# A change to a kernel

A Trainium2 kernel in raw Bass. Each change is traced through the code before it is run; then its result is given, and at the end why.

## The inputs

The reference program's inputs, by name, type and shape:

~~~text
x: float32 [12500, 256]
src: int32 [200000]
dst: int32 [200000]
edge_attr_3: float32 [200000, 3]
L0_gnn_W: float32 [256, 256]
L0_gnn_a_src: float32 [8, 32]
L0_gnn_a_dst: float32 [8, 32]
L0_gnn_edge_W: float32 [256, 3]
L0_gnn_edge_b: float32 [256]
L0_gnn_bias: float32 [256]
L0_mix_Wqkv: float32 [768, 256]
L0_mix_ln1_g: float32 [256]
L0_mix_ln1_b: float32 [256]
L0_mix_W1: float32 [256, 256]
L0_mix_b1: float32 [256]
L0_mix_W2: float32 [256, 256]
L0_mix_b2: float32 [256]
L0_mix_ln2_g: float32 [256]
L0_mix_ln2_b: float32 [256]
L0_ffn_Wr: float32 [256, 8]
L0_ffn_br: float32 [8]
L0_ffn_W1: float32 [8, 256, 512]
L0_ffn_b1: float32 [8, 512]
L0_ffn_W2: float32 [8, 512, 256]
L0_ffn_b2: float32 [8, 256]
L0_ffn_gamma: float32 [256]
L0_ffn_beta: float32 [256]
~~~

## The kernel

This version passes the check below. Parts that the changes do not touch are left out, as marked.

~~~python
import concourse.bass as bass
from concourse import mybir
from contextlib import ExitStack
F32 = mybir.dt.float32
I32 = mybir.dt.int32
I16 = mybir.dt.int16
U8 = mybir.dt.uint8
U32 = mybir.dt.uint32
BF16 = mybir.dt.bfloat16
ALU = mybir.AluOpType
ACT = mybir.ActivationFunctionType
AX = mybir.AxisListType
P = 128
N = 12500
C = 256
H = 8
D = C // H
KC = C // P
NW = -(-N // P)
# ... lines 20 to 26 left out
CE = TC * P
GT = 4
# ... lines 29 to 42 left out
BL = 7
NB = NW // BL
# ... lines 45 to 60 left out
def since(s, n):
    return not isinstance(s, int) or s >= n
class Link:
    def __init__(self, eng, sem, s=0, each=0):
        self.eng, self.sem, self.base, self.each, self.n = eng, sem, s * each, each, 0
    def __call__(self, ins):
        ins.then_inc(self.sem, 1)
        self.n += 1
        assert not self.each or self.n <= self.each, (self.n, self.each)
        self.eng.wait_ge(self.sem, self.base + self.n)
class Phase:
# ... lines 72 to 78 left out
    def sb(self, name, shape, dt=F32):
        return self.ctx.enter_context(self.nc.sbuf_tensor(f"{self.name}_{name}", shape, dt))
    def ps(self, name, shape, dt=F32):
        return self.ctx.enter_context(self.nc.psum_tensor(f"{self.name}_{name}", shape, dt))
    def sem(self, name):
        s = self.ctx.enter_context(self.nc.semaphore(f"{self.name}_{name}"))
        self.nums.append(s)
        return s
# ... lines 87 to 92 left out
    def sems(self, name, n):
        return [self.sem(f"{name}{k}") for k in range(n)]
def rows(dram, i, n=P):
    return dram[bass.ds(i * n, n), :]
def prepare(nc, t, r, ph):
# ... lines 98 to 106 left out
    with Phase(nc, "prep") as f:
# ... lines 108 to 116 left out
        wa = f.ps("wa", [P, KC, 2 * H])
# ... lines 118 to 129 left out
        acc = f.ps("acc", [P, 2, 512])
# ... lines 131 to 150 left out
        (w_in, fold_in, steps_in, tabs_in, hi_s, rest_s, mid_s, lo_s, out_s, diag_s, wa_s, wall_s, link_s, begun_s, acc_s,
         start_s, loc_s, at_s, xloc_s, laid_w0, laid_num, laid, tables_in) = (f.sem(s) for s in (
             "w_in", "fold_in", "steps_in", "tabs_in", "hi", "rest", "mid", "lo", "out", "diag", "wa", "wall", "link", "begun",
# ... lines 154 to 157 left out
        def _(sp):
            eaT = t["eaT"].rearrange("f (a l) -> (f a) l", a=A)
            sp.dma_start(w[:, :], t["ew"]).then_inc(w_in, 16)
# ... lines 161 to 167 left out
            sp.dma_start(firsts[:, :], t["first"].broadcast_to([NX, groups])).then_inc(tabs_in, 16)
            sp.dma_start(lasts[:, :], t["final"].broadcast_to([NX, groups])).then_inc(tabs_in, 16)
            sp.dma_start(r.headsel[:, :], t["c_headsel"]).then_inc(fold_in, 16)
# ... lines 171 to 174 left out
            sp.dma_start(r.ident[:, :], t["c_ident"]).then_inc(fold_in, 16)
            sp.dma_start(r.jrow[:, :], t["c_jrow"]).then_inc(fold_in, 16)
            sp.dma_start(r.valid[:, :], t["c_valid"]).then_inc(fold_in, 16)
# ... lines 178 to 196 left out
        def _(act):
            act.wait_ge(w_in, 16)
            nc.scalar.copy(ws[:, 0, :], w[:, :]).then_inc(hi_s, 1)
            for h in range(2):
                act.wait_ge(x_in[h], 16)
                nc.scalar.copy(xs[:, 0, cols(h)], x[:, cols(h)]).then_inc(hi_s, 1)
            act.wait_ge(rest_s, 1)
            nc.scalar.copy(ws[:, 1, :], w1[:, :]).then_inc(mid_s, 1)
            for h in range(2):
                act.wait_ge(rest_s, 2 + h)
                nc.scalar.copy(xs[:, 1, cols(h)], x1[:, cols(h)]).then_inc(mid_s, 1)
# ... lines 208 to 224 left out
        def _(dve):
            V = nc.vector
            link = Link(dve, link_s)
# ... lines 228 to 236 left out
            V.tensor_tensor(w1[:, :], w[:, :], ws[:, 0, :], ALU.subtract).then_inc(rest_s, 1)
            for h in range(2):
                dve.wait_ge(hi_s, 2 + h)
                V.tensor_tensor(x1[:, cols(h)], x[:, cols(h)], xs[:, 0, cols(h)], ALU.subtract).then_inc(rest_s, 1)
            dve.wait_ge(fold_in, 8 * 16)
            for k in range(KC):
                for side in range(2):
                    V.tensor_scalar(a_diag[:, k, side, :], r.headsel[:, k * H:(k + 1) * H], a_col[:, k, side:side + 1], None,
# ... lines 245 to 266 left out
            link(V.tensor_tensor(loc[:, :, :], drow[:, :, :], w0f[:, :, None].broadcast_to([NW, G, W]), ALU.subtract))
# ... lines 268 to 305 left out
class Stats:
# ... lines 307 to 323 left out
        dve.sem_inc(hold, 1)
        for b in range(self.n):
            last = self.nc.vector.bn_aggr(self.mv[:, u, b, :], self.st[:, u, b, :])
        last.then_inc(var_s, 1)
    def pool_close(self, link, u, power, rstd_s):
        v = self.tmp[:, u, 0, :]
        link(self.nc.gpsimd.tensor_tensor(v, self.mv[:, u, :, 1], power[:, 1, :], ALU.add))
        self.nc.gpsimd.tensor_tensor(self.rstd[:, u, :], v, power[:, 0, :], ALU.pow).then_inc(rstd_s, 1)
    def mean(self, u, b):
        return self.mv[:, u, b, 0:1]
    def scale(self, u, b):
        return self.rstd[:, u, b:b + 1]
def block_rows(dram, i):
    return dram[bass.ds(i * (BL * P), BL * P), :].rearrange("(b p) n -> p b n", p=P)
def node_pass(nc, t, r):
# ... lines 339 to 345 stand in the diff
        q = f.sb("q", [P, 2, BL, C])
        xnT = f.sb("xnT", [P, 2, KC * P])
# ... lines 348 to 369 stand in the diff
        @block.sync
        def _(sp):
            sp.dma_start(off[:, 0, :], t["be2"].broadcast_to([P, C])).then_inc(off_in, 16)
            sp.dma_start(off[:, 1, :], t["bias"].broadcast_to([P, C])).then_inc(off_in, 16)
            for u in range(2):
                sp.dma_start(x[:, u, :, :], block_rows(t["x"], u)).then_inc(x_in[u], 16)
            sp.dma_start(wqkv[:, :, :], t["wqkvT"].rearrange("(k p) n -> p k n", p=P)).then_inc(w_in, 16)
            sp.dma_start(r.headmask[:, :], t["c_headmask"]).then_inc(w_in, 16)
            def body(i, u, turn):
# ... lines 379 to 385 stand in the diff
                sp.dma_start(block_rows(t["d_hw"], i),
                             hsp[:, u, :, :, :].rearrange("p b a c -> p b (a c)")).then_inc(stored[u], 16)
                sp.dma_start(block_rows(t["d_h"], i), h[:, u, :, H:H + CX]).then_inc(stored[u], 16)
                sp.dma_start(t["d_q"][:, bass.ds(i * (BL * C), BL * C)],
                             q[:, u, :, :].rearrange("p b c -> p (b c)")).then_inc(stored[u], 16)
            run(sp, NB, 2, body)
            for u in range(2):
                sp.wait_ge(x_in[u], 16 * (NB // 2 + 1))
                sp.wait_ge(stored[u], 80 * (NB // 2))
# ... lines 395 to 404 stand in the diff
                for b in range(BL):
                    last = stats.take(u, b, x[:, u, b, :])
# ... lines 407 to 422 stand in the diff
                for b in range(BL):
                    m = i * BL + b
                    if b < BL - 2:
                        normal(m + 2, u, b + 2)
                    elif more:
                        if since(i, 1) and b == BL - 2:
                            dve.wait_ge(stored[1 - u], (turn + u) * 80)
                        normal(m + 2, 1 - u, b + 2 - BL, i + 2 if b == BL - 2 else None)
                    leave(m, (u * BL + b) % 2, u, b)
                    if b == 2 and more:
                        statistics(i + 1, 1 - u, turn + u, Link(dve, link_s, i + 1, 1))
            statistics(0, 0, 0, Link(dve, link_s, 0, 1))
            normal(0, 0, 0, 1)
# ... lines 436 to 444 stand in the diff
            pool.wait_ge(off_in, 32)
            nc.gpsimd.tensor_tensor(off[:, 0, :], off[:, 0, :], off[:, 1, :], ALU.add).then_inc(off_s, 1)
            nc.gpsimd.memset(r.power[:, 0, :], -0.5).then_inc(off_s, 1)
            nc.gpsimd.memset(r.power[:, 1, :], LN_EPS).then_inc(off_s, 1)
            pool.wait_ge(off_s, 3)
            def close(i, u):
                pool.wait_ge(var_s, i + 1)
                stats.pool_close(Link(pool, pool_link, i, 1), u, r.power, rstd_s)
            def body(i, u, turn):
                pool.wait_ge(x_in[u], turn * 16 + 16)
                if since(i, 2):
                    pool.wait_ge(stored[u], turn * 80)
                pool.sem_inc(r.pool_hold, 1)
                for b in range(BL):
                    nc.gpsimd.tensor_tensor(xb[:, u, b, :], x[:, u, b, :], off[:, 0, :], ALU.add).then_inc(xb_s, 1)
                    m, w = i * BL + b, (u * BL + b) % 2
                    pool.wait_ge(h_hi_s, m + 1)
                    pool.sem_inc(r.pool_hold, 1)
                    if since(m, 2):
                        pool.wait_ge(h_lo_s, m - 1)
                        pool.sem_inc(r.pool_hold, 1)
                    nc.gpsimd.tensor_tensor(rest[:, w, :], h[:, u, b, 0:C + H], hsp[:, u, b, 0, :],
                                            ALU.subtract).then_inc(rest_s, 1)
                    if since(m, 1):
                        last_part(m - 1, 1 - w, u if b else 1 - u, (b - 1) % BL)
                    if b == 3 and (not isinstance(i, int) or i < NB - 1):
                        close(i + 1, 1 - u)
            def last_part(m, w, u, b):
                pool.wait_ge(h_mid_s, m + 1)
                pool.sem_inc(r.pool_hold, 1)
                nc.gpsimd.tensor_tensor(hsp[:, u, b, 2, :], rest[:, w, :], hsp[:, u, b, 1, :],
                                        ALU.subtract).then_inc(h_lo_s, 1)
            close(0, 0)
            run(pool, NB, 2, body, tail=1)
            last_part(NW - 1, (NW - 1) % 2, (NB - 1) % 2, BL - 1)
        @block.scalar
        def _(act):
            def turned(m, w):
                act.wait_ge(xT_s, m + 1)
                nc.scalar.copy(xnT[:, w, :], p_t[:, w, :]).then_inc(xTc_s, 1)
            def body(i, u, turn):
                for b in range(BL):
                    m, w = i * BL + b, (u * BL + b) % 2
                    if not isinstance(i, int) or m + 1 < NW:
# ... lines 489 to 497 stand in the diff
                        act.wait_ge(stored[u], turn * 80)
                    nc.scalar.copy(hsp[:, u, b, 0, :], h[:, u, b, 0:C + H]).then_inc(h_hi_s, 1)
                    if since(m, 1):
                        middle(m - 1, 1 - w, u if b else 1 - u, (b - 1) % BL)
            def middle(m, w, u, b):
                act.wait_ge(rest_s, m + 1)
                nc.scalar.copy(hsp[:, u, b, 1, :], rest[:, w, :]).then_inc(h_mid_s, 1)
# ... lines 505 to 516 stand in the diff
                if since(m, 1):
                    pe.wait_ge(xTc_s, m)
                for c in range(KC):
                    last = nc.tensor.transpose(p_t[:, w, c * P:(c + 1) * P], xn[:, u, b, c * P:(c + 1) * P],
                                               r.ident[:, :])
                last.then_inc(xT_s, 1)
            def products(m, w):
                pe.wait_ge(xTc_s, m + 1)
                if since(m, 2):
                    pe.wait_ge(h_s, m - 1)
                    pe.wait_ge(k_s, m - 1)
                for c in range(KC):
# ... lines 529 to 546 stand in the diff
                for b in range(BL):
                    m, w = i * BL + b, (u * BL + b) % 2
                    if b < BL - 1:
                        turn_tile(m + 1, 1 - w, u, b + 1)
                    elif not isinstance(i, int) or i < NB - 1:
# ... lines 552 to 565 stand in the diff
    EARLY = 4
    LATE = {b: [] for b in range(BL)}
    for j in range(BL):
        LATE[2 + j * (BL - 2) // BL].append(j)
    with Phase(nc, "mix") as f:
        con = f.sb("con", [P, 2 * KC * C + 4 * C + 3 * KC])
        w1 = con[:, 0:KC * C].rearrange("p (k n) -> p k n", k=KC)
        w2 = con[:, KC * C:2 * KC * C].rearrange("p (k n) -> p k n", k=KC)
        vec = con[:, 2 * KC * C:2 * KC * C + 4 * C].rearrange("p (k n) -> p k n", k=4)
        b1 = con[:, 2 * KC * C + 4 * C:2 * KC * C + 4 * C + KC]
        col = con[:, 2 * KC * C + 4 * C + KC:2 * KC * C + 4 * C + 3 * KC].rearrange("p (k n) -> p k n", k=2)
        ones = f.sb("ones", [3, P], BF16)
        brow = f.sb("brow", [3, C], BF16)
        q = f.sb("q", [P, 2, BL, C])
        xn = f.sb("xn", [P, 2, BL, C])
# ... lines 581 to 591 left out
        rest = x1T[0:3, :, :]
        off = hT.rearrange("p a k n -> p (a k n)").bitcast(BF16)[0:3, 0:3 * C].rearrange("p (a n) -> p a n", a=3)
        stats1, stats2 = Stats(nc, f, "one"), Stats(nc, f, "two")
        p_t = f.ps("p_t", [P, 2, 512])
        p_x = f.ps("p_x", [P, 2, 512])
        p_h = f.ps("p_h", [P, 2, 512])
        p_y = f.ps("p_y", [P, 2, 512])
        qxn_in, x_in, stored = f.sems("qxn_in", 2), f.sems("x_in", 2), f.sems("stored", 2)
        (w_in, t_s, a_s, yx_s, x1_s, xT_s, xTc_s, h_s, hT_s, y_s, o_s, gn_s, sum2_s, norm2_s, a_link, st1_link,
         st2_link, var1_s, rstd1_s, var2_s, rstd2_s, pool_link, be1_s, ready) = (
             f.sem(s) for s in (
                 "w_in", "t", "a", "yx", "x1", "xT", "xTc", "h", "hT", "y", "o", "gn", "sum2", "norm2", "a_link",
                 "st1_link", "st2_link", "var1", "rstd1", "var2", "rstd2", "pool_link", "be1",
                 "ready"))
        off_link, as_s = f.sem("off_link"), f.sem("as")
# ... lines 607 to 611 left out
        def exists(i, b, d):
            return not isinstance(i, int) or i * BL + b + d < NW
        @block.sync
        def _(sp):
            def load(i, u):
                sp.dma_start(q[:, u, :, :].rearrange("p b c -> p (b c)"),
                             t["d_q"][:, bass.ds(i * (BL * C), BL * C)]).then_inc(qxn_in[u], 16)
                sp.dma_start(xn[:, u, :, :], block_rows(t["d_xn"], i)).then_inc(qxn_in[u], 16)
            def body(i, u, turn):
                if not isinstance(i, int) or i + 2 < NB:
                    sp.wait_ge(yx_s, i * BL + BL)
                    load(i + 2, u)
                if since(i, 2):
                    sp.wait_ge(o_s, i * BL - BL)
                    sp.dma_start(block_rows(t["d_x1"], i - 2), o[:, u, :, :]).then_inc(stored[u], 16)
                sp.dma_start(x[:, u, :, :], block_rows(t["d_xb"], i)).then_inc(x_in[u], 16)
                if since(i, 1):
                    for k in landed(1 - u):
                        spill(turn - 1 + u, k)
                        if not isinstance(i, int) or i < NB - 1:
# ... lines 632 to 642 left out
            sp.dma_start(con[:, :], t["mix_con"]).then_inc(w_in, 16)
# ... lines 644 to 648 left out
            for i in range(NB - 2, NB):
                sp.wait_ge(o_s, i * BL + BL)
                sp.dma_start(block_rows(t["d_x1"], i), o[:, i % 2, :, :]).then_inc(stored[i % 2], 16)
            for u in range(2):
                sp.wait_ge(qxn_in[u], 32 * (NB // 2))
                sp.wait_ge(x_in[u], 16 * (NB // 2))
                sp.wait_ge(stored[u], 16 * (NB // 2))
# ... lines 656 to 659 left out
        def _(dve):
            dve.wait_ge(w_in, 16)
# ... lines 662 to 667 left out
            link(nc.vector.tensor_tensor(rest[:, 0, :], vec[0:3, 1, :], vec[0:3, 3, :], ALU.add))
            link(nc.vector.tensor_copy(off[:, 0, :], rest[:, 0, :]))
            link(nc.vector.tensor_tensor(rest[:, 1, :], rest[:, 0, :], off[:, 0, :], ALU.subtract))
            link(nc.vector.tensor_copy(off[:, 1, :], rest[:, 1, :]))
            link(nc.vector.tensor_tensor(off[:, 2, :], rest[:, 1, :], off[:, 1, :], ALU.subtract))
            link(nc.vector.tensor_scalar(brow[:, :], off[:, 0, :], r.ident[0:3, 0:1], None, ALU.mult))
            link(nc.vector.scalar_tensor_tensor(brow[:, :], off[:, 1, :], r.ident[0:3, 1:2], brow[:, :], ALU.mult, ALU.add))
            nc.vector.scalar_tensor_tensor(brow[:, :], off[:, 2, :], r.ident[0:3, 2:3], brow[:, :], ALU.mult,
                                           ALU.add).then_inc(ready, 1)
            def attend(n, w, u, b):
                link = Link(dve, a_link, n, 2)
                dve.wait_ge(t_s, n + 1)
                pt = p_t[:, w, 0:KC * (P + HC)].rearrange("p (c n) -> p c n", c=KC)
# ... lines 681 to 683 left out
                for c in range(KC):
                    last = nc.vector.tensor_tensor(y4[:, c, :, :], pt[:, c, 0:P].rearrange("p (h d) -> p h d", h=HC),
                                                   z[:, w, c, :, None].broadcast_to([P, HC, D]), ALU.mult)
                last.then_inc(a_s, 1)
            def add_xn(n, u, b, turn):
# ... lines 689 to 692 left out
                nc.vector.tensor_tensor(y[:, u, b, :], y[:, u, b, :], xn[:, u, b, :], ALU.add).then_inc(yx_s, 1)
# ... lines 694 to 698 left out
            def normal1(n, u, b, i):
                if b == 0:
                    dve.wait_ge(rstd1_s, i + 1)
                nc.vector.tensor_scalar(x1[:, b, :], y[:, u, b, :], stats1.mean(u, b), stats1.scale(u, b),
# ... lines 703 to 717 left out
            def normal2(n, u, b, blocks):
                if b == 0:
                    dve.wait_ge(var2_s, blocks)
                nc.vector.scalar_tensor_tensor(o[:, u, b, :], o[:, u, b, :], stats2.mean(u, b), vec[:, 2, :],
                                               ALU.subtract, ALU.mult).then_inc(norm2_s, 1)
            def finish(n, u, b, blocks, arrived):
# ... lines 724 to 728 left out
                nc.vector.scalar_tensor_tensor(o[:, u, b, :], o[:, u, b, :], stats2.scale(u, b), x[:, u, b, :],
                                               ALU.mult, ALU.add).then_inc(o_s, 1)
            def body(i, u, turn):
                for b in range(BL):
# ... lines 733 to 736 left out
                    if since(m, 2):
                        v, a, w = at(i, u, b, 2 * BL - 2)
                        if a == 0 and since(i, 2):
                            dve.wait_ge(stored[v], turn * 16)
# ... lines 741 to 780 left out
        def _(pool):
# ... lines 782 to 795 left out
            def close(stats, var_s, rstd_s, n, i, u):
                pool.wait_ge(var_s, i + 1)
                stats.pool_close(Link(pool, pool_link, n, 1), u, r.power, rstd_s)
            def body(i, u, turn):
                for b in range(BL):
# ... lines 801 to 804 left out
                    if b == 4 and (not isinstance(i, int) or i + 1 < NB):
# ... lines 806 to 812 left out
        def _(act):
            act.wait_ge(ready, 3 + KC)
            def turned(n, w):
                act.wait_ge(xT_s, n + 1)
                nc.scalar.copy(x1T[:, w, :], p_x[:, w, 0:C]).then_inc(xTc_s, 1)
            def body(i, u, turn):
                for b in range(BL):
# ... lines 820 to 822 left out
                    act.wait_ge(h_s, m + 1)
# ... lines 824 to 833 left out
            def origin(turn, k):
                act.wait_ge(gat[k], turn * (16 * GG) + 16 * GG)
                nc.scalar.copy(asr[:, bass.ds((turn * GM + k) * (GG * H), GG * H)].rearrange("p (k h) -> p k h", h=H),
# ... lines 837 to 843 left out
        def _(pe):
            pe.wait_ge(w_in, 16)
# ... lines 846 to 851 left out
            def read(n, w, u, b, turn):
# ... lines 853 to 856 left out
                for c in range(KC):
                    last = nc.tensor.matmul(p_t[:, w, c * (P + HC):(c + 1) * (P + HC)], q[:, u, b, c * P:(c + 1) * P],
                                            r.kvbd[:, c, :], start=True, stop=True)
                last.then_inc(t_s, 1)
            def turn_tile(n, w, u, b):
                pe.wait_ge(x1_s, n + 1)
                for c in range(KC):
                    last = nc.tensor.transpose(p_x[:, w, c * P:(c + 1) * P], x1[:, b, c * P:(c + 1) * P],
                                               r.ident[:, :])
                last.then_inc(xT_s, 1)
            def inner(n, w):
                pe.wait_ge(xTc_s, n + 1)
# ... lines 869 to 872 left out
                last.then_inc(h_s, 1)
# ... lines 874 to 899 left out
def edge_scores(nc, t, r, ph, al, spare, asr):
# ... lines 901 to 909 left out
    with Phase(nc, "score") as f:
# ... lines 911 to 923 left out
        p_enc = f.ps("p_enc", [P, 2, 2 * C])
        p_hd = f.ps("p_hd", [P, 2, 2, 512])
        hw_in, dl_in, ea_in = f.sems("hw_in", BS), f.sems("dl_in", 2), f.sems("ea_in", 2)
        gat, kept, ring_in = r.score_gat, f.sems("kept", RB), f.sems("ring_in", RB)
        (w_in, mt_s, enc_s, hd_s, rel_s, pr_s, ad_s, as_s, red_s, add_s, wide_s, src_s) = (
            f.sem(s) for s in ("w_in", "mt", "enc", "hd", "rel", "pr", "ad", "as", "red", "add", "wide", "src"))
# ... lines 930 to 937 left out
        def _(sp):
# ... lines 939 to 942 left out
            sp.dma_start(ew[:, :], t["d_ew"]).then_inc(w_in, 16)
            def load(i, b):
                sp.dma_start(dl8[:, b, :], t["d_loc"][bass.ds(i, 1), :].broadcast_to([P, BW + W])).then_inc(dl_in[b], 16)
                thrice = lambda o, n: t["d_ea"][None, :, bass.ds(o, n)].broadcast_to([3, 3 * EF, n])
# ... lines 947 to 956 left out
            def body(i, u, turn):
# ... lines 958 to 962 left out
                if not isinstance(i, int) or i + 1 < NBL:
# ... lines 964 to 988 left out
        def _(dve):
# ... lines 990 to 1028 left out
            def body(i, u, turn):
                for n, m, v in units(i):
                    if n % XU == 0:
# ... lines 1032 to 1034 left out
                        elif not isinstance(i, int) or i + 1 < NBL:
# ... lines 1036 to 1057 left out
        def _(act):
# ... lines 1059 to 1063 left out
            def target(m, v):
                act.wait_ge(pr_s, m + 1)
                nc.scalar.copy(pr[:, v, :, :, D:D + 1].rearrange("p k h o -> p k (h o)"), p_hd[:, v, :, 0:H]).then_inc(ad_s, 1)
            def keep(g, q, turn):
                k = q % RB
                act.wait_ge(gat[k], (turn * (GU // RB) + q // RB) * (16 * GG) + 16 * GG)
                nc.scalar.copy(asr[:, bass.ds((g + NE) * (GG * H), GG * H)].rearrange("p (k h) -> p k h", h=H),
                               hg[:, k, :, C:CX]).then_inc(as_s, 1)
            def widen(i, u, turn, j):
# ... lines 1073 to 1078 left out
                nc.scalar.copy(dl[:, b, o:o + W], dl8[:, b, o:o + W]).then_inc(wide_s, 1)
            def body(i, u, turn):
                for n, m, v in units(i):
# ... lines 1082 to 1087 left out
                    if n >= UN - 3 and n % 2 and (not isinstance(i, int) or i + 1 < NBL):
# ... lines 1089 to 1097 left out
        def _(pe):
            pe.wait_ge(w_in, 16)
# ... lines 1100 to 1126 left out
def edge_softmax(nc, t, r, al, ex, a, row):
    cols = lambda b: slice(b * 2, b * 2 + 2) if isinstance(b, int) else bass.ds(b * 2, 2)
# ... lines 1129 to 1134 left out
    with Phase(nc, "soft") as f:
# ... lines 1136 to 1144 left out
        crow = r.kvbd[0:1, :, 0:P]
        carry = f.sb("carry", [P, 2])
        one = f.sb("one", [1, 1])
        p_a = f.ps("p_a", [P, 2, 512])
        p_e = f.ps("p_e", [P, 2, 512])
        p_row = f.ps("p_row", [1, 4, P])
        p_c = f.ps("p_c", [P, 2])
        dst_in = f.sems("dst_in", NPC)
        (slot_s, head_s, turned, got, pen_s, tail_s, flat_s, link_s, rows_s, row_ps, crow_s, carry_ps, diff_s, exp_s, back_s, kept_s) = (
            f.sem(s) for s in ("slot", "head", "turned", "got", "pen", "tail", "flat", "link", "rows", "row_ps", "crow", "carry_ps",
                               "diff", "exp", "back", "kept"))
        di = ex[:, 0:CE + 4].bitcast(I32)
# ... lines 1157 to 1165 left out
        def _(pe):
            def there(b, u, turn):
# ... lines 1168 to 1170 left out
                for k in range(2):
                    last = nc.tensor.transpose(p_a[:, u, k * P:(k + 1) * P], slot[:, u, k, :], r.ident[:, :])
# ... lines 1173 to 1175 left out
            for k in range(4):
                last = nc.tensor.transpose(p_row[:, k, :], ends[:, k:k + 1], r.ident[:, :])
            last.then_inc(row_ps, 1)
            pe.wait_ge(crow_s, 1)
            for k in range(2):
                last = nc.tensor.matmul(p_c[:, k:k + 1], crow[:, k, :], one[:, :], start=True, stop=True)
            last.then_inc(carry_ps, 1)
            def home(b, u, turn):
                pe.wait_ge(exp_s, b + 1)
# ... lines 1185 to 1192 left out
        def _(act):
            def there(b, u, turn):
                act.wait_ge(turned, b + 1)
                nc.scalar.copy(a[:, bass.ds(b * (2 * P), 2 * P)], p_a[:, u, 0:2 * P]).then_inc(got, 1)
            run(act, PAIRS, 2, there)
            act.wait_ge(flat_s, 4)
            nc.scalar.activation(tail[:, :], di[:, 1:CE + 1], ACT.Identity, bias=firstf[:, 1:2], scale=FAR).then_inc(tail_s, 1)
            act.wait_ge(rows_s, 4)
            for j in range(NPC):
                nc.scalar.activation(pen[:, j * PIECE:(j + 1) * PIECE], di[:, 1 + j * PIECE:1 + (j + 1) * PIECE], ACT.Identity,
                                     bias=firstf[:, 0:1], scale=-FAR).then_inc(head_s, 1)
# ... lines 1204 to 1207 left out
            for b in range(PAIRS):
# ... lines 1209 to 1212 left out
                nc.scalar.activation(w, w, ACT.Exp).then_inc(exp_s, 1)
# ... lines 1214 to 1271 left out
def edge_sums(nc, t, r, ph, ex, acc):
    with Phase(nc, "sum") as f:
# ... lines 1274 to 1276 left out
        mm = f.sb("mm", [P, 2, GT, P])
# ... lines 1278 to 1280 left out
        start_in = f.sem("start_in")
        dst_in, landed, x_s, den_s, m_s, o_s, acc_s = (
            f.sem(s) for s in ("dst_in", "landed", "x", "den", "m", "o", "acc"))
# ... lines 1284 to 1306 left out
        def _(dve):
# ... lines 1308 to 1315 left out
            def body(s, u, turn):
# ... lines 1317 to 1328 left out
                nc.vector.tensor_tensor(x[:, v, :, 0:C].rearrange("p k (h d) -> p k h d", h=H), rows_g,
                                        eg[:, :, :, None].broadcast_to([P, GT, H, D]), ALU.mult).then_inc(x_s, 1)
# ... lines 1331 to 1336 left out
        def _(act):
            def body(s, u, turn):
# ... lines 1339 to 1341 left out
                nc.scalar.copy(x[:, u % 2, :, C:CX],
                               ex[:, bass.ds(g * (GT * H), GT * H)].rearrange("p (k h) -> p k h", h=H)).then_inc(den_s, 1)
# ... lines 1344 to 1358 left out
def node_update(nc, t, r, acc, spare):
    with Phase(nc, "upd") as f:
# ... lines 1361 to 1365 left out
        stats = Stats(nc, f, "x2")
        zero = f.sb("zero", [P, P])
        p_x = f.ps("p_x", [P, 2, 512])
        p_m = f.ps("p_m", [P, KC])
        x1_in, stored = f.sems("x1_in", 2), f.sems("stored", 2)
        mul_s, x2_s, xf_s, xT_s, xTc_s, link_s, st_link, zero_s, mean_s, var_s, rstd_s, pool_link = (
            f.sem(s) for s in ("mul", "x2", "xf", "xT", "xTc", "link", "st_link", "zero", "mean", "var",
# ... lines 1373 to 1375 left out
        def _(sp):
            def load(i, u):
                sp.dma_start(x1[:, u, :, :], block_rows(t["d_x1"], i)).then_inc(x1_in[u], 16)
            def store(i, u):
                sp.wait_ge(xTc_s, i * BL + BL)
                sp.sem_inc(r.hold, 1)
                sp.dma_start(t["d_xfT"][:, :, bass.ds(i * (BL * P), BL * P)], xfT[:, u, :, :]).then_inc(stored[u], 16)
# ... lines 1383 to 1392 left out
            for u in range(2):
                sp.wait_ge(x1_in[u], 16 * (NB // 2))
                sp.wait_ge(stored[u], 16 * (NB // 2))
        @block.vector
        def _(dve):
            nc.vector.memset(zero[:, :], 0.0).then_inc(zero_s, 1)
# ... lines 1399 to 1414 left out
            def normal(i, u):
                dve.wait_ge(rstd_s, i + 1)
                if since(i, 2):
                    dve.wait_ge(xTc_s, i * BL - BL)
# ... lines 1419 to 1434 left out
            nc.vector.tensor_scalar(r.mean[:, :], p_m[:, :], 1.0 / N, None, ALU.mult).then_inc(zero_s, 1)
# ... lines 1436 to 1448 left out
        def _(act):
            def body(i, u, turn):
                for b in range(BL):
                    act.wait_ge(xT_s, i * BL + b + 1)
                    if b == 0 and since(i, 2):
                        act.wait_ge(stored[u], turn * 16)
                    nc.scalar.copy(xfT[:, u, :, b * P:(b + 1) * P],
                                   p_x[:, (u * BL + b) % 2, 0:C].rearrange("p (k n) -> p k n", k=KC)).then_inc(xTc_s, 1)
            run(act, NB, 2, body)
        @block.tensor
        def _(pe):
            pe.wait_ge(zero_s, 1)
            nc.tensor.matmul(p_m[:, :], zero[:, :], r.ident[:, 0:KC], start=True, stop=False, skip_group_check=True)
            def body(i, u, turn):
                for b in range(BL):
                    m, w = i * BL + b, (u * BL + b) % 2
                    pe.wait_ge(xf_s, m + 1)
                    if since(m, 2):
                        pe.wait_ge(xTc_s, m - 1)
# ... lines 1468 to 1473 left out
                    last.then_inc(xT_s, 1)
# ... lines 1475 to 1477 left out
def route(nc, t, r, q):
    with Phase(nc, "route") as f:
        wr = f.sb("wr", [P, KC, XP])
        row = lambda n, w=XP: f.sb(n, [1, w])
        br, io, lg, ex, rw, big, sc, eq, pick, r2 = (row(n) for n in ("br", "io", "lg", "ex", "rw", "big", "sc", "eq", "pick", "r2"))
        s1, idx, top, tw = row("s1", 2), row("idx", 2), row("top", 2), row("tw", 2)
        idx_i = f.sb("idx_i", [1, 2], I32)
        one = f.sb("one", [1, P])
# ... lines 1486 to 1489 left out
        w_in, e_in, l_s, x_s, a_s, i_s, tw_s, pw_s, link_s = (
            f.sem(s) for s in ("w_in", "e_in", "l", "x", "a", "i", "tw", "pw", "link"))
        block = f.block()
        @block.sync
        def _(sp):
            sp.dma_start(wr[:, :, :], t["wr"].rearrange("(k p) n -> p k n", p=P)).then_inc(w_in, 16)
            sp.dma_start(br[:, :], t["br"]).then_inc(w_in, 16)
            sp.dma_start(io[:, :], t["c_jrow"][0:1, 0:XP]).then_inc(w_in, 16)
            sp.wait_ge(i_s, 1)
            for k in range(2):
# ... lines 1500 to 1503 left out
                sp.dma_start(b2e[:, k, :], t["ffn_b2"][bass.ds(e, 1), :].broadcast_to([P, C])).then_inc(e_in, 16)
            sp.dma_start(q.g[:, :], t["ffn_g"].broadcast_to([P, C])).then_inc(e_in, 16)
            sp.dma_start(q.be[:, :], t["ffn_be"].broadcast_to([P, C])).then_inc(e_in, 16)
            sp.wait_ge(e_in, 10 * 16)
        @block.vector
        def _(dve):
# ... lines 1510 to 1512 left out
            def exp():
# ... lines 1514 to 1526 left out
            dve.wait_ge(w_in, 48)
# ... lines 1528 to 1559 left out
        def _(act):
            for n in range(3):
                act.wait_ge(x_s, n + 1)
                nc.scalar.activation(ex[:, :], lg[:, :], ACT.Exp).then_inc(a_s, 1)
        @block.tensor
        def _(pe):
            pe.wait_ge(w_in, 48)
# ... lines 1567 to 1570 left out
            nc.tensor.matmul(p_w[:, :], one[:, :], tw[:, :], start=True, stop=True).then_inc(pw_s, 1)
def experts(nc, t, r, q, acc, spare):
    B = 2
# ... lines 1574 to 1576 left out
    with Phase(nc, "ffn") as f:
        xT = f.sb("xT", [P, 2, KC, B * P])
# ... lines 1579 to 1581 left out
        stats = Stats(nc, f, "y", B)
# ... lines 1583 to 1585 left out
        stored = f.sems("stored", 2)
        f_s, h_s, y_s, sum_s, norm_s, o_s, xf_s, xfb_s, st_link, norm_link = (f.sem(s) for s in (
# ... lines 1588 to 1591 left out
        def _(sp):
            def load(i, u):
                sp.dma_start(xT[:, u, :, :], t["d_xfT"][:, :, bass.ds(i * (B * P), B * P)]).then_inc(xT_in[u], 16)
            def store(i, u):
                sp.wait_ge(o_s, i + 1)
                sp.dma_start(t["out"][bass.ds(i * (B * P), B * P), :].rearrange("(b p) n -> p b n", p=P),
                             o[:, u, :, :]).then_inc(stored[u], 16)
# ... lines 1599 to 1607 left out
            for u in range(2):
                n = (NF + 1 - u) // 2
                sp.wait_ge(xT_in[u], 16 * n)
                sp.wait_ge(stored[u], 16 * n)
        @block.tensor
        def _(pe):
            def down(i, u):
                if since(i, 2):
                    pe.wait_ge(sum_s, i * B - B)
                for b in range(B):
                    for j in range(J):
                        pe.wait_ge(h_s, i * J + j + 1) if b == 0 else None
# ... lines 1620 to 1622 left out
            def body(i, u, turn):
                pe.wait_ge(xT_in[u], turn * 16 + 16)
                for j in range(J):
                    if j >= 4 or since(i, 1):
                        pe.wait_ge(h_s, i * J + j - 3)
# ... lines 1628 to 1653 left out
        def _(act):
            def body(i, u, turn):
                if since(i, 2):
                    act.wait_ge(y_s, i - 1)
                for j in range(J):
                    act.wait_ge(f_s, i * J + j + 1)
                    nc.scalar.activation(hT[:, u, j, :], p_f[:, j % 4, 0:B * P], ACT.Gelu,
                                         bias=q.b1[:, j // FK, j % FK:j % FK + 1]).then_inc(h_s, 1)
            run(act, NF, 2, body)
        @block.vector
        def _(dve):
# ... lines 1665 to 1671 left out
            def finish(i, u, turn):
                dve.wait_ge(y_s, i + 1)
                dve.wait_ge(xfb_s, i * B + B)
                if since(i, 2):
                    dve.wait_ge(stored[u], turn * 16)
                for b in range(B):
                    last = nc.vector.tensor_tensor(o[:, u, b, :], p_y[:, u, b, :], xf[:, u, b, :], ALU.add)
                    last.then_inc(sum_s, 1)
                dve.wait_ge(sum_s, i * B + B)
# ... lines 1681 to 1699 left out
def gps_layer(nc, t):
    with Phase(nc, "all") as f:
        r = Tensors()
        r.ident, r.jrow, r.jcol = f.sb("ident", [P, P]), f.sb("jrow", [P, P]), f.sb("jcol", [P, 1])
        r.headsel, r.valid = f.sb("headsel", [P, KC * H]), f.sb("valid", [P, NW])
        r.hold, r.pool_hold = f.sem("hold"), f.sem("pool_hold")
        r.xrow_in, r.mix_gat, r.score_gat = f.sem("xrow_in"), f.sems("mix_gat", GM), f.sems("score_gat", RB)
        r.power = f.sb("power", [P, 2, BL])
        r.kvbd, r.mean = f.sb("kvbd", [P, KC, P + 4]), f.sb("mean", [P, KC])
        with Phase(nc, "edge") as g:
# ... lines 1710 to 1715 left out
                r.headmask = k.sb("headmask", [P, P])
                prepare(nc, t, r, steps)
                node_pass(nc, t, r)
            ex = g.sb("ex", [P, CE + 4])
# ... lines 1720 to 1802 left out
~~~

## The check

Each version is built for the chip and then run in the instruction-level simulator with its race detector on. The run must end, and the outputs must be finite and agree with the reference within bounds. A version can fail by a data race, a semaphore race, a deadlock, NaN or inf, wrong values, a read of memory that it has not written, or a refusal by the build. The simulator fills memory that was never written with NaN and refuses most reads of bytes that still belong to an earlier tile.

## Change 1, to the kernel above

~~~diff
--- before.py
+++ after.py
@@ -339,7 +339,7 @@
     with Phase(nc, "node") as f:
         wqkv = f.sb("wqkv", [P, KC, 3 * C])
         x = f.sb("x", [P, 2, BL, C])
-        xn = f.sb("xn", [P, 2, BL, C])
+        xn = f.sb("xn", [P, 2, BL, C + 1])
         h = f.sb("h", [P, 2, BL, C + 2 * H])
         hsp = f.sb("hsp", [P, 2, BL, 3, C + H], BF16)
         rest = f.sb("rest", [P, 2, C + H])
@@ -348,22 +348,23 @@
         neg = f.sb("neg", [P, 2, 2, C])
         ex = f.sb("ex", [P, 2, 2, C])
         k = f.sb("k", [P, 2, C])
-        v = f.sb("v", [P, 2, KC, P + 1])
+        kx = f.sb("kx", [P, KC, C])
+        kxT = f.sb("kxT", [P, KC, C])
         xb = f.sb("xb", [P, 2, BL, C])
         off = f.sb("off", [P, 2, C])
         zero = f.sb("zero", [P, P])
         stats = Stats(nc, f, "x")
         p_t = f.ps("p_t", [P, 2, C])
-        p_q = f.ps("p_q", [P, 2, 512])
+        p_qk = f.ps("p_qk", [P, 2, 2, C])
         p_h = f.ps("p_h", [P, 2, 512])
-        p_kv = f.ps("p_kv", [P, 2, 2, C])
-        p_sum = f.ps("p_sum", [P, KC, P + 1])
+        p_sum = f.ps("p_sum", [P, KC, 512])
+        p_vk = f.ps("p_vk", [P, KC, P])
         x_in = f.sems("x_in", 2)
         stored = f.sems("stored", 2)
-        (w_in, xn_s, xT_s, xTc_s, mm_s, h_s, h_hi_s, rest_s, h_mid_s, h_lo_s, neg_s, exp_s, k_s, v_s, kv_used, link_s, zero_s,
-         sum_s) = (f.sem(s) for s in (
-             "w_in", "xn", "xT", "xTc", "mm", "h", "h_hi", "rest", "h_mid", "h_lo", "neg", "exp", "k", "v", "kv_used",
-             "link", "zero", "sum"))
+        (w_in, xn_s, xT_s, xTc_s, mm_s, h_s, h_hi_s, rest_s, h_mid_s, h_lo_s, neg_s, exp_s, k_s, one_s, kv_used, link_s, zero_s,
+         sum_s, kx_s, kxT_s, kxTc_s, vk_s) = (f.sem(s) for s in (
+             "w_in", "xn", "xT", "xTc", "mm", "h", "h_hi", "rest", "h_mid", "h_lo", "neg", "exp", "k", "one", "kv_used",
+             "link", "zero", "sum", "kx", "kxT", "kxTc", "vk"))
         off_in, off_s, xb_s, var_s, rstd_s, pool_link = (
             f.sem(s) for s in ("off_in", "off", "xb", "var", "rstd", "pool_link"))
         block = f.block()
@@ -379,7 +380,7 @@
                 sp.wait_ge(xb_s, i * BL + BL)
                 sp.wait_ge(xn_s, i * BL + BL)
                 sp.dma_start(x[:, u, :, :], block_rows(t["x"], i + 2)).then_inc(x_in[u], 16)
-                sp.dma_start(block_rows(t["d_xn"], i), xn[:, u, :, :]).then_inc(stored[u], 16)
+                sp.dma_start(block_rows(t["d_xn"], i), xn[:, u, :, 0:C]).then_inc(stored[u], 16)
                 sp.dma_start(block_rows(t["d_xb"], i), xb[:, u, :, :]).then_inc(stored[u], 16)
                 sp.wait_ge(k_s, i * BL + BL)
                 sp.wait_ge(h_lo_s, i * BL + BL)
@@ -395,10 +396,14 @@
         @block.vector
         def _(dve):
             nc.vector.memset(zero[:, :], 0.0).then_inc(zero_s, 1)
+            nc.vector.memset(xn[:, :, :, C:C + 1], 1.0).then_inc(one_s, 1)
+            dve.wait_ge(one_s, 1)
             def normal(m, u, b, blocks=None):
                 if blocks is not None:
                     dve.wait_ge(rstd_s, blocks)
-                nc.vector.tensor_scalar(xn[:, u, b, :], x[:, u, b, :], stats.mean(u, b), stats.scale(u, b),
+                if isinstance(m, int) and m == NW - 1:
+                    nc.vector.tensor_copy(xn[:, u, b, C:C + 1], r.valid[:, m:m + 1])
+                nc.vector.tensor_scalar(xn[:, u, b, 0:C], x[:, u, b, :], stats.mean(u, b), stats.scale(u, b),
                                         ALU.subtract, ALU.mult).then_inc(xn_s, 1)
             def statistics(i, u, turn, link):
                 dve.wait_ge(x_in[u], turn * 16 + 16)
@@ -407,16 +412,14 @@
                 stats.hand_over(dve, link, r.hold, u, last, var_s)
             def leave(m, w, u, b):
                 dve.wait_ge(mm_s, m + 1)
-                nc.vector.tensor_scalar(neg[:, w, 0, :], p_kv[:, w, 0, :], 0.0, None, ALU.min)
-                nc.vector.tensor_scalar(neg[:, w, 1, :], p_q[:, w, 0:C], 0.0, None, ALU.min).then_inc(neg_s, 1)
+                nc.vector.tensor_scalar(neg[:, w, :, :], p_qk[:, w, :, :], 0.0, None, ALU.min).then_inc(neg_s, 1)
                 nc.vector.tensor_copy(h[:, u, b, :], p_h[:, w, 0:C + 2 * H]).then_inc(h_s, 1)
                 if since(m, 2):
                     dve.wait_ge(kv_used, m - 1)
-                nc.vector.tensor_copy(v[:, w, :, P], r.valid[:, bass.ds(m, 1)].broadcast_to([P, KC]))
                 dve.wait_ge(exp_s, m + 1)
-                nc.vector.scalar_tensor_tensor(q[:, u, b, :], p_q[:, w, 0:C], 0.0, ex[:, w, 1, :],
+                nc.vector.scalar_tensor_tensor(q[:, u, b, :], p_qk[:, w, 0, :], 0.0, ex[:, w, 0, :],
                                                ALU.max, ALU.add)
-                nc.vector.scalar_tensor_tensor(k[:, w, :], p_kv[:, w, 0, :], 0.0, ex[:, w, 0, :],
+                nc.vector.scalar_tensor_tensor(k[:, w, :], p_qk[:, w, 1, :], 0.0, ex[:, w, 1, :],
                                                ALU.max, ALU.add).then_inc(k_s, 1)
             def body(i, u, turn):
                 more = not isinstance(i, int) or i < NB - 1
@@ -436,9 +439,11 @@
             normal(1, 0, 1)
             run(dve, NB, 2, body, tail=1)
             dve.wait_ge(sum_s, 1)
+            nc.vector.tensor_copy(kx[:, :, :], p_sum[:, :, 0:C]).then_inc(kx_s, 1)
+            dve.wait_ge(vk_s, 1)
             for c in range(KC):
-                nc.vector.tensor_tensor(r.kvbd[:, c, 0:P], p_sum[:, c, 0:P], r.headmask[:, :], ALU.mult).then_inc(link_s, 1)
-                nc.vector.tensor_scalar(r.kvbd[:, c, P:P + 4], r.headsel[:, 0:4], p_sum[:, c, P:P + 1], None,
+                nc.vector.tensor_tensor(r.kvbd[:, c, 0:P], p_vk[:, c, :], r.headmask[:, :], ALU.mult).then_inc(link_s, 1)
+                nc.vector.tensor_scalar(r.kvbd[:, c, P:P + 4], r.headsel[:, 0:4], p_sum[:, c, C:C + 1], None,
                                         ALU.mult).then_inc(link_s, 1)
         @block.gpsimd
         def _(pool):
@@ -489,9 +494,7 @@
                         turned(m + 1, 1 - w)
                     act.wait_ge(neg_s, m + 1)
                     if since(m, 2):
-                        act.wait_ge(kv_used, m - 1)
-                    nc.scalar.copy(v[:, w, :, 0:P], p_kv[:, w, 1, :].rearrange("p (c n) -> p c n", c=KC)).then_inc(v_s, 1)
-                    act.wait_ge(v_s, m + 1)
+                        act.wait_ge(k_s, m - 1)
                     nc.scalar.activation(ex[:, w, :, :], neg[:, w, :, :], ACT.Exp).then_inc(exp_s, 1)
                     act.wait_ge(h_s, m + 1)
                     if since(i, 2) and b == 0:
@@ -505,12 +508,15 @@
             turned(0, 0)
             run(act, NB, 2, body, tail=1)
             middle(NW - 1, (NW - 1) % 2, (NB - 1) % 2, BL - 1)
+            act.wait_ge(kxT_s, KC)
+            for c in range(KC):
+                nc.scalar.copy(kxT[:, c, :], p_t[:, c, :]).then_inc(kxTc_s, 1)
         @block.tensor
         def _(pe):
             pe.wait_ge(w_in, 32)
             pe.wait_ge(zero_s, 1)
             for c in range(KC):
-                nc.tensor.matmul(p_sum[:, c, :], zero[:, :], wqkv[:, 0, 0:P + 1], start=(c == 0), stop=False,
+                nc.tensor.matmul(p_sum[:, c, 0:C + 1], zero[:, :], wqkv[:, 0, 0:C + 1], start=True, stop=False,
                                  skip_group_check=True)
             def turn_tile(m, w, u, b):
                 pe.wait_ge(xn_s, m + 1)
@@ -529,18 +535,17 @@
                     nc.tensor.matmul(p_h[:, w, 0:C + 2 * H], xnT[:, w, c * P:(c + 1) * P], r.wall[:, c, :],
                                      start=(c == 0), stop=(c == KC - 1))
                 for c in range(KC):
-                    nc.tensor.matmul(p_kv[:, w, :, :], xnT[:, w, c * P:(c + 1) * P], wqkv[:, c, C:3 * C],
+                    nc.tensor.matmul(p_qk[:, w, 1, :], xnT[:, w, c * P:(c + 1) * P], wqkv[:, c, C:2 * C],
                                      start=(c == 0), stop=(c == KC - 1))
                 for o in range(KC):
                     for c in range(KC):
-                        last = nc.tensor.matmul(p_q[:, w, o * P:(o + 1) * P], wqkv[:, c, o * P:(o + 1) * P],
+                        last = nc.tensor.matmul(p_qk[:, w, 0, o * P:(o + 1) * P], wqkv[:, c, o * P:(o + 1) * P],
                                                 xnT[:, w, c * P:(c + 1) * P], start=(c == 0), stop=(c == KC - 1))
                 last.then_inc(mm_s, 1)
-            def sums(m, w):
+            def sums(m, w, u, b):
                 pe.wait_ge(k_s, m + 1)
-                pe.wait_ge(v_s, m + 1)
                 for c in range(KC):
-                    last = nc.tensor.matmul(p_sum[:, c, :], k[:, w, c * P:(c + 1) * P], v[:, w, c, :],
+                    last = nc.tensor.matmul(p_sum[:, c, 0:C + 1], k[:, w, c * P:(c + 1) * P], xn[:, u, b, :],
                                             start=False, stop=False, skip_group_check=True)
                 last.then_inc(kv_used, 1)
             def body(i, u, turn):
@@ -552,14 +557,25 @@
                         turn_tile(m + 1, 1 - w, 1 - u, 0)
                     products(m, w)
                     if since(m, 1):
-                        sums(m - 1, 1 - w)
+                        sums(m - 1, 1 - w, u if b else 1 - u, (b - 1) % BL)
             turn_tile(0, 0, 0, 0)
             run(pe, NB, 2, body, tail=1)
-            sums(NW - 1, (NW - 1) % 2)
+            sums(NW - 1, (NW - 1) % 2, (NB - 1) % 2, BL - 1)
             for c in range(KC):
-                last = nc.tensor.matmul(p_sum[:, c, :], zero[:, :], wqkv[:, 0, 0:P + 1], start=False, stop=True,
+                last = nc.tensor.matmul(p_sum[:, c, 0:C + 1], zero[:, :], wqkv[:, 0, 0:C + 1], start=False, stop=True,
                                         skip_group_check=True)
             last.then_inc(sum_s, 1)
+            pe.wait_ge(kx_s, 1)
+            for c in range(KC):
+                for o in range(KC):
+                    last = nc.tensor.transpose(p_t[:, c, o * P:(o + 1) * P], kx[:, o, c * P:(c + 1) * P], r.ident[:, :])
+                last.then_inc(kxT_s, 1)
+            pe.wait_ge(kxTc_s, KC)
+            for o in range(KC):
+                for c in range(KC):
+                    last = nc.tensor.matmul(p_vk[:, o, :], kxT[:, c, o * P:(o + 1) * P], wqkv[:, c, 2 * C + o * P:2 * C + (o + 1) * P],
+                                            start=(c == 0), stop=(c == KC - 1))
+            last.then_inc(vk_s, 1)
 def mixer(nc, t, r, spare, asr):
     HC = H // KC
     AHEAD = BL + 4
~~~

### Trace

1. The diff, hunk by hunk.
   - Buffers: `xn` gets a column, `[P, 2, BL, C + 1]`. `v` goes; `kx` and `kxT` `[P, KC, C]` come. `p_q` and `p_kv` become `p_qk` `[P, 2, 2, C]`, `p_sum` becomes `[P, KC, 512]`, and `p_vk` `[P, KC, P]` is new.
   - Semaphores: `v_s` goes; `one_s`, `kx_s`, `kxT_s`, `kxTc_s`, `vk_s` come.
   - Sync: the `d_xn` store reads columns `0:C`.
   - Vector: memset of column C, a copy of `r.valid` for the last tile, one merged `neg`, swapped q/k halves, and a new epilogue.
   - Scalar: the `v` copy and its waits go, `k_s` is waited instead, and there is an epilogue copy to `kxT`.
   - Tensor: `p_sum` spans 257 columns, k and q products go to `p_qk`, `sums` reads `xn`, and an epilogue adds transposes and `p_vk`.

2. PSUM layout in bytes per partition: `p_t` 2*256*4 = 2048, `p_qk` 2*2*256*4 = 4096, `p_h` 4096, `p_sum` 2*512*4 = 4096, `p_vk` 2*128*4 = 1024. The sum is 15360. The old set was 2048 + 4096 + 4096 + 4096 + 1032 = 15368. In whole banks both take 8. Each `p_qk[:, w]` is exactly 2048 bytes, one bank, and each `p_sum[:, c]` is one bank. A matmul of 257 columns uses 1028 bytes of its bank. It fits.

3. SBUF: `xn` grows 2*7*4 = 56 bytes, `kx` and `kxT` add 4096, and `v` frees 2*2*129*4 = 2064. The net is +2088 bytes. Some of the outer buffers of `gps_layer` are left out, so no total can be formed.

4. Accumulation bits. Can a `start=True` in the shared `p_qk` bank hurt? The k group runs c=0 (start) and c=1 (stop) to its end; then q o=0 does the same, then o=1. The Trainium skill's PSUM page says a first matmul clears the bits of its whole bank but not the data. No group is open when another starts. For `p_sum`, the old `start=(c == 0)` suited one shared bank. Now c=0 and c=1 lie in two banks and each zero matmul has `start=True` over `0:C + 1` and all 128 partitions, so each bank is cleared and seeded. `sums` then adds 257 columns with `start=False`. `p_vk` has its two groups one after the other. All close.

5. Reuse of `p_qk[:, w]`. `products(m, w)` waits `h_s` and `k_s` at m-1. On Vector, `leave(m-2)` reads `p_qk` in the `neg`, q and k instructions; the last carries `k_s`, reaching m-1. The Vector queue is strict FIFO and the increment comes with the last reader. First trips: m=0 and 1 use fresh banks; m=2 waits `k_s >= 1`; m=97 waits 96. Scalar no longer reads this bank, so no Scalar/Vector collision can arise there.

6. The halves. `p_qk[:, w, 0]` is q, `[..., 1]` is k. `neg` copies that order, `ex` keeps it, q uses `ex[:, w, 0, :]` and k uses `ex[:, w, 1, :]`. Both are consistent. Each `scalar_tensor_tensor` has only one PSUM tensor input.

7. Waits removed on Scalar. Does writing `ex[:, w]` at m still follow Vector's reads at m-2? `act.wait_ge(k_s, m - 1)` asks for the k instruction of tile m-2, which follows the q one. Yes. Is `neg[:, w]` safe from Vector at m? Vector already waited `exp_s >= m-1` in `leave(m-2)`. The old `kv_used` wait also guarded `v`, which is gone. On Vector the `kv_used` wait stays before the write of `k[:, w]`. `turned(m+1)` writes `xnT[1-w]` after `xT_s >= m+2`, whose transposes follow `products(m-1)`; the skill states matmuls complete in program order. Closed.

8. New reader of `xn`: `sums(m-1, 1 - w, u if b else 1 - u, (b - 1) % BL)`. For b=0 this gives the other half and b=6, which is tile m-1. The final call has (13 % 2, 6) = slot (1, 6) for tile 97. Can Vector overwrite a slot before `sums` has read it? Tile m's slot is rewritten by `normal(m + 14)`, run in the trip of tile m+12. Before it, `leave(m+11)` waited `kv_used >= m+10`, while the read of tile m brings `kv_used` to m+1. For tile 0: `normal(14)` runs at trip 12, after `leave(11)` waited 10. For tile 83: `normal(97)` runs at trip 95, after `leave(94)` waited 93, above 84. Ordered by nine tiles to spare.

9. Column C. The memset fills all 14 slots with 1.0, and `dve.wait_ge(one_s, 1)` orders any later rewrite. PE first reads it after `k_s >= 1`, a Vector increment issued after that wait. The last tile: 12500 - 97*128 = 84 valid rows, so only tile 97 needs the mask. `isinstance(m, int) and m == NW - 1` is met in the peeled trip: i=13, b=4 gives m=95 and `normal(97, 1, 6)`. Is i an int there? `run` is left out, but `more = not isinstance(i, int) or i < NB - 1` must become false at i=13, else `statistics(14, ...)` would be issued. The copy goes to a [P, 1] slot from a [P, 1] column of `r.valid`, loaded in `prepare` and previously read at the same phase. Its old reader, `sums(83)`, is covered by step 8; its new reader `sums(97)` waits `k_s >= 98`, a later Vector increment.

10. The store of `xn[:, u, :, 0:C]` reads 7 runs of 256 floats per partition, the destination having the same `p b n` shape. Five stores per block still give 80, so the `turn * 80` waits agree. Column C is not touched by it. Transposes index below C only.

11. Epilogue order. PE's closing matmuls give `sum_s` 1; Vector copies `p_sum[:, :, 0:C]` to `kx` and increments `kx_s`; PE transposes into `p_t`. Was `p_t` still being read? `products(97)` waited `xTc_s >= 98`, so all Scalar reads were done. `p_t` holds both halves in one bank; does Scalar read c=0 while PE writes c=1? `act.wait_ge(kxT_s, KC)` demands 2, after both. PE waits `kxTc_s >= 2` before reading `kxT`, then `vk_s` 1 releases Vector. Scalar reaches its wait after `middle(97)`, which needs Pool's `rest_s` 98; Pool needs only Scalar and Vector work and Sync's DMAs, all already issued. No cycle. PE's `p_vk` writes occupy another bank.

12. Arithmetic. `kx[:, o, f]` is the sum of k (chunk o) times xn feature f. `kxT[:, c, o*P:]` is the transpose of `kx[:, o, c*P:]`, and `p_vk[:, o]` sums over c `kx[o][:, c chunk]` times `wqkv[:, c, 2*C + o*P:...]`. That is k-transpose times v for block o, with k on partitions as before the change. The v columns start at 2C in both versions, and no bias was added to v. Rows past N were unmasked in the old k-times-v sum and are treated the same, since v is linear in xn. The key sum is column C, read as `p_sum[:, c, C:C + 1]`, still intact. All of this is fp32, so only rounding order changes.

13. Names: no printed line still reads `v`, `v_s`, `p_q` or `p_kv`. New operands are fp32; Tensor reads SBUF only and writes PSUM only; Pool gets none of the new tensors.

14. Weighing: no fault is found. The riskiest new access is PE's late read of `xn[:, u, b, :]` in `sums` against the slot's rewrite; `dve.wait_ge(kv_used, m - 1)` closes it. The remaining doubt is the unseen SBUF total, growing 2088 bytes. The forecast is that the version passes.

Verdict before the run: it passes the check (chance of passing: 88 in 100).

### Result

The version passed the check. It also gave the right result on a Trainium2 chip.

## Why change 1 passed

A near version failed with a data race:

~~~text
PsumBankConflict: PSUM bank conflict (core 0): Activation READ(node_p_t) and the earlier PE WRITE(node_p_t) both use PSUM bank 0, partitions 0-31, and nothing orders them: the earlier instruction is PE instruction #1196 and engine Activation is only synchronized with PE instructions through #1194.
Prior Instruction I-2676 :  PE Matmult out=[dt.float32@node_p_t_set+384:[[512, 128], [1, 128]]] in=[dt.float32@all_ident_set:[[128, 128], [1, 128]], dt.float32@node_kx_set+384:[[512, 128], [1, 128]]] start_tensor_calc=True stop_tensor_calc=True is_transpose=True tile_size=(128, 128) tile_position=(0, 0)  update:S[node_kxT]++1
[cut]
~~~

From that version to this one:

~~~diff
--- before.py
+++ after.py
@@ -509,6 +509,6 @@
             run(act, NB, 2, body, tail=1)
             middle(NW - 1, (NW - 1) % 2, (NB - 1) % 2, BL - 1)
+            act.wait_ge(kxT_s, KC)
             for c in range(KC):
-                act.wait_ge(kxT_s, c + 1)
                 nc.scalar.copy(kxT[:, c, :], p_t[:, c, :]).then_inc(kxTc_s, 1)
         @block.tensor
~~~

The tightest place is the new tail that reuses `p_t`. Each `p_t[:, c, :]` is 256 floats, 1024 bytes, so c=0 and c=1 together fill one 2 KiB bank. PE transposes into both halves, and Scalar copies both to `kxT`.

The near version waited `act.wait_ge(kxT_s, c + 1)` inside the loop. Scalar could then copy half 0 once `kxT_s` reached 1, while PE was still writing half 1.

The message names this pair: an Activation READ of `node_p_t` and PE instruction #1196, whose output at offset 384 is c=1, o=1. Activation was synchronized only through #1194, likely the last transpose of c=0. The bytes differ, but the message reports the bank. The Trainium skill's PSUM page gives the same rule: two engines must not be on one bank and quadrant at once, even at disjoint columns.

`act.wait_ge(kxT_s, KC)` before the loop puts both copies after all four transposes. `pe.wait_ge(kxTc_s, KC)` orders PE's reads of `kxT` after the copies, and `p_vk` lies in another bank. The other new long-lived read, `xn` in `sums`, is covered by `dve.wait_ge(kv_used, m - 1)`.

The trace in hindsight. The forecast was right. Step 11 decided it: it asked whether Scalar reads c=0 while PE writes c=1 and closed that with the wait for 2, the line the near version lacks. The recounts agree: 15360 PSUM bytes in eight banks, +2088 SBUF bytes, 84 valid rows in tile 97, and nine tiles between `kv_used >= m+10` and m+1. Step 14 ranked the `xn` read as riskiest, while the near run shows the `p_t` bank was the closer call. Step 9 leaned on the left-out `run` for an integer i at 13, and step 3 could form no SBUF total; the pass settles that the build had room, and the right values agree with the masked last tile.

To carry over. When an epilogue reuses a PSUM tensor whose parts share one bank and quadrant, check that the reading engine waits for the last write to that bank, not just to the part it reads, or that the writing engine waits for that read before it writes the other part.
